# A change to a kernel

A Trainium2 kernel in raw Bass. Each change is traced through the code before it is run; then its result is given, and at the end why.

## The inputs

From the reference program:

~~~python
kernel_name = 'mk_hybrid_d1_jaxref_r8_16f0fa'
~~~

The reference program's inputs, by name, type and shape:

~~~text
L0_attn_a_x: float32 [8, 512, 128]
L0_attn_a_in_proj_w: float32 [512, 128]
L0_attn_a_sel_proj_w: float32 [2072, 128]
L0_attn_a_out_proj_w: float32 [128, 512]
L0_attn_a_A_log: float32 [8]
L0_attn_a_dt_bias: float32 [8]
L0_attn_a_rms_weight: float32 [512]
L0_attn_b_in_proj_w: float32 [384, 128]
L0_attn_b_in_proj_b: float32 [384]
L0_attn_b_out_proj_w: float32 [128, 128]
L0_attn_b_out_proj_b: float32 [128]
L0_ffn_weight: float32 [128, 128]
L0_ffn_alpha: float32 [1]
L0_ffn_bias: float32 [128]
~~~

## The kernel

This version passes the check below. Parts that the changes do not touch are left out, as marked.

~~~python
from contextlib import ExitStack
import numpy as np
import concourse.bass as bass
from concourse import mybir
F32 = mybir.dt.float32
ALU = mybir.AluOpType
ACT = mybir.ActivationFunctionType
AX = mybir.AxisListType
BF16 = mybir.dt.bfloat16
F32R = mybir.dt.float32r
P = 128
NB = 8
NC = 4
NT = NB * NC
H = 8
HH = 4
N = 128
PD = 64
D = 128
UNITS = 2 * NB
AH = 16
AD = D // AH
BIAS_Q, BIAS_KV, BIAS_F, BIAS_O = 0, 4 * D, 8 * D, 12 * D
BIAS = 16 * D
SC = 48
COS, SIN, BAND, SW, CD = 0, 8, 16, 32, 40
EPS_LN, EPS_RMS = 1e-5, 1e-6
TERNARY = 0.7
TWO_PI = 2.0 * np.pi
ROUND = 1.5 * 2.0 ** 23
WARM_STATS, WARM_NORM, WARM_SCALARS, WARM_ANGLE, WARM_LAST = 4, 1, 4, 2, 2
USES = [[("T", g), ("F", g), ("T", 2 + g), ("KV", 2 * g), ("KV", 2 * g + 1), ("Q", g),
         ("T", 4 + g), ("O", g), ("T", 6 + g), ("F", 2 + g)] for g in range(2)]
# ... lines 34 to 59 stand in the diff
    pieces.append((PLACE[name], emit, name in ENDING))
    pieces.sort(key=lambda piece: piece[0] % UNITS)
def first_chunk(c):
    return isinstance(c, int) and c == 0
def in_ending(c):
    return isinstance(c, int) and c == NC - 1
def at_span(pieces, c, k, low, high, first):
    for at, emit, ends in pieces:
        if k >= UNITS:
            if k + low <= at < k + high and not ends:
                emit(c)
        elif k + low <= at % UNITS < k + high and not (first and at >= UNITS):
            chunk = c - 1 if at >= UNITS else c
            if not (ends and in_ending(chunk)):
                emit(chunk)
def run_chunks(eng, step, pieces, before_loop=None):
    for k in range(-LEAD, UNITS):
        step(0, k, pieces, first=True)
    if before_loop is not None:
        before_loop()
    with eng.Fori(1, NC - 1) as c:
        for k in range(UNITS):
            step(c, k, pieces)
    for k in range(2 * UNITS):
        step(NC - 1, k, pieces, last=True)
def present(first, last):
# ... lines 86 to 91 stand in the diff
    return len(GSTEPS) * c + GSTEPS.index(name) + 1
def x_step(name, c):
    return len(XSTEPS) * c + XSTEPS.index(name) + 1
def half_of(use):
    return use[1] // 2 if use[0] == "KV" else use[1] % 2
def use_done(use, c):
    uses = USES[half_of(use)]
    return len(uses) * c + uses.index(use) + 1
def has_state(c, k):
    return not (isinstance(c, int) and c == NC - 1 and k >= 0)
def numbered(steps):
    return {name: at + 1 for at, name in enumerate(steps) if name is not None}
PA = numbered(["scal_w"] + [n for c in range(NC) for n in (("xn", c, 0), ("T", c, 0), ("T", c, 1))] +
              [("W", 0), ("W", 2), "a", "abs", ("W", 1), "es", "ez", "lz", "alpha", ("W", 3), "w_out", ("W", 4), "dec", "cd", "suf",
               "rows_a", "rows", "mean", "sin", "packed", ("W", 6), ("W", 7)])
PV = numbered(["even", ("bn", 0), ("aggr", 0), ("bn", 1), ("aggr", 1), ("xn", 0, 1), ("bn", 2), ("aggr", 2), ("xn", 1, 1),
               ("bn", 3), ("aggr", 3), ("xn", 2, 1), ("scal", 0, 0), ("scal", 0, 1), ("xn", 3, 1), ("scal", 1, 0), ("scal", 1, 1),
# ... lines 109 to 111 left out
PP = numbered(["scal_w"] + [n for c in range(NC) for n in ([("T", c, 0), ("T", c, 1)] + ([("W", 0), ("W", 2)] if c == NC - 1 else []) +
                                                           [("scal", c, 0), ("scal", c, 1)])] +
              [("W", g) for g in (1, 3, 5, 4)] + ["phi", "cums", "rows", "shifts", ("W", 6), ("W", 7)])
PG = numbered([n for c in range(NC) for n in (("ve", c), ("mean", c), ("rs", c), ("sh", c))] +
              ["rms", "above", "below", "tern"])
TV = numbered([("q", 0), ("q", 1), ("s", 0), ("q", 2), ("s", 1), ("s", 2), ("s", 3), ("max", 0), ("sub", 0), ("q", 4), ("s", 4),
               ("sum", 0), ("rec", 0), ("wp", 0), ("w", 0), ("v", 0), ("v", 1), ("q", 5), ("s", 5), ("q", 6), ("s", 6), ("s", 7),
               ("max", 1), ("sub", 1), ("ao", 0), ("st", 0), ("mv", 0), ("ao", 1), ("st", 1), ("mv", 1),
               ("sum", 1), ("rec", 1), ("wp", 1), ("w", 1), ("v", 5), ("v", 6), ("v", 7), ("a", 6), ("a", 7), ("h", 6), ("h", 7),
               ("xn", 0), ("xn", 1), ("ao", 2), ("st", 2), ("mv", 2), ("ao", 3), ("st", 3), ("mv", 3),
               ("af", 0), ("af", 1), ("xn", 2), ("xn", 3), ("af", 2), ("af", 3)])
# ... lines 123 to 132 left out
def hybrid_block(nc, x, in_w, sel_w, out_w, a_log, dt_bias, rms_w, qkv_w, qkv_b, ob_w, ob_b, f_w, f_alpha, f_b, out):
    ctx = ExitStack()
    with ctx:
        def sb(name, shape):
            return ctx.enter_context(nc.sbuf_tensor(name, shape, F32))
        def sem(name):
            return ctx.enter_context(nc.semaphore(name))
# ... lines 140 to 178 left out
        small = sb("small", [P, 24, NT * H])
# ... lines 180 to 197 left out
        ks = area[:, 0:1024].rearrange("p (s e) -> p s e", s=NB)
        vals = area[:, 2048:3072].rearrange("p (e r) -> p e r", r=NB)
        vals_last = area[:, 2048:3072].rearrange("p (r e) -> p r e", r=NB)
        xres = area[:, 3072:4096].rearrange("p (s d) -> p s d", s=NB)
        xn = area[:, 4096:5120].rearrange("p (s d) -> p s d", s=NB)
        xnT_f = area[:, 5120:6144].rearrange("p (s d) -> p s d", s=NB)
        prod = area[:, 6144:8192].rearrange("p (k e) -> p k e", k=2)
        att = area[:, 8192:9216]
        att_s = att.rearrange("p (s h r) -> p s h r", s=NB, r=NB)
        amax = sb("amax", [P, NB, AH])
        asum = sb("asum", [P, NB, AH])
# ... lines 209 to 244 left out
        w_last = sb("w_last", [P, 3, AH * NB])
        wide = [turned[:, 1024 * k:1024 * k + 1024] for k in range(4)] + [prod[:, 0], prod[:, 1]] + arow
# ... lines 247 to 249 left out
        ld_x = [sem(f"ld_x{c}") for c in range(NC)]
        ld_scal, ld_sel, ld_w, ld_small = sem("ld_scal"), sem("ld_sel"), sem("ld_w"), sem("ld_small")
        ld_bias, bias_in, bias_split = sem("ld_bias"), sem("bias_in"), sem("bias_split")
        consts = sem("consts")
        pv, pg, pa, pp = sem("pro_vector"), sem("pro_gpsimd"), sem("pro_scalar"), sem("pro_tensor")
        rows_stored = sem("rows_stored")
        xT_first, xT_stored, xh_act, xl_dve = sem("xT_first"), sem("xT_stored"), sem("xh_act"), sem("xl_dve")
        packed_done = sem("packed_done")
        xt_in, sct_in = [sem("xt_in0"), sem("xt_in1")], [sem("sct_in0"), sem("sct_in1")]
        arow_in, drow_in = [sem("arow_in0"), sem("arow_in1")], [sem("drow_in0"), sem("drow_in1")]
        b_pe, c_pe, u_pe, tb_pe, tc_pe, g_pe = (sem(n) for n in ("b_pe", "c_pe", "u_pe", "tb_pe", "tc_pe", "g_pe"))
        y_pe, s_pe, o_pe = sem("y_pe"), sem("s_pe"), sem("o_pe")
        l_dve, m_dve, yi_dve, y_dve = (sem(n) for n in ("l_dve", "m_dve", "yi_dve", "y_dve"))
# ... lines 263 to 271 stand in the diff
            return ps[:, k, :]
        def half(g):
            return slice(4 * g, 4 * g + 4)
        def pair(p):
            return slice(2 * p, 2 * p + 2)
        bank_of = [7, 3, 0, 2, 7, 4, 7, 3]
# ... lines 278 to 283 stand in the diff
        def _(sp):
            sp.dma_start(scal_raw, sel_w[2 * H * N + 3 * H - P:2 * H * N + 3 * H, :]).then_inc(ld_scal, 16)
            for c in range(NC):
                sp.dma_start(x_all[:, NB * c:NB * (c + 1), :], x_rows[c]).then_inc(ld_x[c], 16)
            def spread(v, n):
                return v.unsqueeze(0).broadcast_to([P, n])
            smalls = [(dtb[:], spread(dt_bias, H)), (alog[:], spread(a_log, H)),
                      (alpha_c[:], spread(f_alpha, 1))]
            for dst, src in smalls:
                sp.dma_start(dst, src).then_inc(ld_small, 16)
            with nc.allow_non_contiguous_dma("four columns of weights"):
                sp.dma_start(rms_c[:], rms_w.rearrange("(j p) -> p j", p=P)).then_inc(ld_small, 16)
            sp.dma_start(bias_row[0:3], qkv_b.rearrange("(r d) -> r d", d=D)).then_inc(ld_bias, 16)
            sp.dma_start(bias_row[3:4], f_b.unsqueeze(0)).then_inc(ld_bias, 16)
            sp.dma_start(bias_row[4:5], ob_b.unsqueeze(0)).then_inc(ld_bias, 16)
# ... lines 299 to 301 left out
            for dst, src in [(in_raw, in_w.rearrange("(r p) d -> p r d", p=P)), (out_raw, out_w),
                             (qkv_raw, qkv_w.rearrange("(r p) d -> p r d", p=P)), (ob_raw, ob_w), (f_raw, f_w)]:
                sp.dma_start(dst, src).then_inc(ld_w, 16)
# ... lines 305 to 315 left out
            def spread_bias(k):
                sp.wait_ge(bias_split, 5)
                for at, n, j, row in ((BIAS_Q, 1, 0, 0), (BIAS_KV, 2, 0, 1), (BIAS_KV, 2, 1, 2), (BIAS_F, 1, 0, 3), (BIAS_O, 1, 0, 4)):
                    sp.dma_start(bias3[k:k + 1, at:at + 4 * D].rearrange("o (r n d) -> o r n d", n=n, d=D)[:, :, j],
                                 bias_parts[k][row:row + 1].unsqueeze(1).broadcast_to([1, 4 // n, D])).then_inc(bias_in, 16)
            sp.wait_ge(pa, PA["rows"])
# ... lines 322 to 324 left out
            def tile_loads(c, b):
# ... lines 326 to 331 left out
                sp.dma_start(arow[i2], alpha_of_tile[tile].unsqueeze(0)
                             .broadcast_to([P, H * P])).then_inc(arow_in[i2], 16)
# ... lines 334 to 338 left out
                rows = decay_of_tile[tile]
                for k in range(2):
                    sp.dma_start(drow[i2][64 * k:64 * k + 64].rearrange("p (r t) -> p r t", t=P),
                                 rows[k].unsqueeze(0).broadcast_to([64, 4, P])).then_inc(drow_in[i2], 16)
# ... lines 343 to 360 left out
        def f_alone(use, c):
            name = use[0] + str(use[1])
            return isinstance(c, int) and c == NC - 1 and PLACE[name] >= UNITS
# ... lines 364 to 368 left out
        def q_bank(g):
            return bank(BK_F[g])
        def by_row(a):
            return a.rearrange("p (r e) -> p r e", r=NB)
# ... lines 373 to 377 left out
        def query_of(row):
            return row.unsqueeze(1).broadcast_to([P, NB, D])
        def weights_of(row):
            return row.unsqueeze(2).broadcast_to([P, NB * AH, AD])
# ... lines 382 to 386 left out
        def _(pool):
            def select(t, src, base, mult, step, op, fill):
                return pool.affine_select(out=t, in_=src, compare_op=op, fill=fill, base=base,
# ... lines 390 to 411 left out
            for c in range(NC):
                pool.wait_ge(pv, PV["aggr", c])
                start_tick(pool.tensor_scalar(rstd4[:, c], mv4[:, c, :, 1], 1.0, EPS_LN, ALU.mult, ALU.add), ("ve", c))
# ... lines 415 to 420 left out
            for g in range(2):
                pool.memset(ones3[:, P // 2 * g:P // 2 * (g + 1)], 1.0).then_inc(rows_free[g], 16)
# ... lines 423 to 441 left out
            def rotate(dst, by_cos, by_sin):
                out, zc, zs = (a.rearrange("p (h j n) -> p j h n", h=HH, j=2) for a in (dst, by_cos, by_sin))
                pool.tensor_tensor(out[:, 0], zc[:, 0], zs[:, 1], ALU.subtract)
                return pool.tensor_tensor(out[:, 1], zc[:, 1], zs[:, 0], ALU.add)
# ... lines 446 to 452 left out
            def band_of(c, k):
# ... lines 454 to 458 left out
                mask = bandm[:].rearrange("p (a k) -> p a k", k=2).unsqueeze(1).broadcast_to([P, HH, P // 2, 2])
                vals = scalars(c, k)[:, BAND + 2 * HH * h:BAND + 2 * HH * (h + 1)].rearrange("p (h k) -> p h k", k=2)
                pool.tensor_tensor(band[h].rearrange("p (h a k) -> p h a k", h=HH, k=2), mask,
                                  vals.unsqueeze(2).broadcast_to([P, HH, P // 2, 2]), ALU.mult).then_inc(band_pool, 1)
# ... lines 463 to 467 left out
            def weigh_u(c, k):
# ... lines 469 to 475 left out
                w = scalars(c, k)[:, SW + HH * h:SW + HH * h + HH].unsqueeze(2).broadcast_to([P, HH, PD])
# ... lines 477 to 479 left out
            def rms_root(c, g):
                rr = rr_f[:, half(g)]
                pool.wait_ge(o_dve, NB * c + 4 * g + 4)
                pool.tensor_tensor(rr, oraw[:, half(g), D], eps_rms[:, half(g)], ALU.add).then_inc(f_g[g], 1)
                pool.wait_ge(f_g[g], g_step("ms", c))
                pool.tensor_tensor(rr, rr, mhalf[:, half(g)], ALU.pow).then_inc(f_g[g], 1)
            def ln_root(c, k, g):
                rs = rs_f[:, half(g)]
                pool.wait_ge(f_v[g], v_step(f"var{k}", c))
                pool.tensor_tensor(rs, mv_f[:, half(g), 1], eps_ln[:, half(g)], ALU.add).then_inc(f_g[g], 1)
                pool.tensor_scalar(sh_f[:, half(g)], mv_f[:, half(g), 0], -1.0, 0.0, ALU.mult, ALU.add).then_inc(f_g[g], 1)
                pool.wait_ge(f_g[g], g_step(f"ve{k}", c))
# ... lines 492 to 498 stand in the diff
                    place(pieces, f"rs{k}:{g}", lambda c, k=k, g=g: ln_root(c, k, g))
            def step(c, k, pieces, first=False, last=False):
                ok = present(first, last)
                if k % 2 == 0:
                    if ok(k - 1) and has_state(c, k - 1):
                        weigh_u(c, k - 1)
                    at_span(pieces, c, k, 0, 0.25, first)
                    if ok(k, 1):
                        add_c(c, k)
                    at_span(pieces, c, k, 0.25, 0.417, first)
                    if ok(k) and has_state(c, k):
                        weigh_u(c, k)
# ... lines 511 to 535 left out
            def scores_of(s):
                pool.wait_ge(ta, TA["qc", s // 4])
                tick(pool.tensor_tensor(by_row(wide[s]), query_of(q_last[:, s // 4, :]), ks, ALU.mult), ("q", s))
            def values_of(s):
                pool.wait_ge(tv, TV["wp", s // 4])
                tick(pool.tensor_tensor(wide[s].rearrange("p (x d) -> p x d", d=AD), weights_of(w_last[:, s - 2, :]),
                                        vals_last.rearrange("p r (h d) -> p (r h) d", d=AD), ALU.mult), ("v", s))
            def root_of(p):
                rs = rs_f[:, pair(p)]
                pool.wait_ge(tv, TV["mv", p])
                tick(pool.tensor_tensor(rs, mv_f[:, pair(p), 1], eps_ln[:, pair(p)], ALU.add), ("ve", p))
                pool.wait_ge(tg, TG["ve", p])
                tick(pool.tensor_tensor(rs, rs, mhalf[:, pair(p)], ALU.pow), ("rs", p))
            for g in range(2):
                pool.wait_ge(f_q[g], 2 * NC)
# ... lines 551 to 561 left out
        def _(act):
            def evac(dst, src):
                return act.activation(dst, src, ACT.Copy)
# ... lines 565 to 571 left out
            def x_high(c, b):
                act.wait_ge(xt_in[b % 2], 16 * (NB // 2 * c + b // 2 + 1))
                after(act, c_pe, 2 * (NB * c + b) - 2)
                evac(xt_hi[b % 2], xt[b % 2]).then_inc(xh_act, 1)
            def high_part(g):
                act.wait_ge(pp, PP["W", g])
                hi = w_sel_hi[:, 512 * g:512 * g + 512] if g < 4 else w_in_hi[:]
                tick(evac(hi, bank(bank_of[g])), ("W", g))
            act.wait_ge(pp, PP["scal_w"])
            tick(evac(w_scal[:], bank(0)[:, 0:P]), "scal_w")
            for c in range(NC):
# ... lines 583 to 587 left out
                tick(last, ("xn", c, 0))
                for g in range(2):
                    act.wait_ge(pp, PP["T", c, g])
                    at = NB * c + 4 * g
                    tick(evac(xnT[:, at:at + 4, :].rearrange("p j t -> p (j t)"), bank(1 + g)), ("T", c, g))
# ... lines 593 to 619 left out
            act.wait_ge(pp, PP["rows"])
            tick(evac(rows_sb[:, 0, :, 1:P], bank(4)[:, 0:2 * P].rearrange("p (k t) -> p k t", k=2)[:, :, 1:P]), "rows_a")
            tick(evac(rows_sb[:, 1, :, :], bank(4)[:, 2 * P:4 * P].rearrange("p (k t) -> p k t", k=2)), "rows")
# ... lines 623 to 628 left out
            def u_out(c, k):
# ... lines 630 to 634 left out
                evac(u_nat[i2], bank(BK_M)).then_inc(u_act, 1)
            def b_turn(c, k, part):
                h, i2, n = k % 2, (k // 2) % 2, UNITS * c + k
                if part == 0:
# ... lines 639 to 642 left out
                for q in (2 * part, 2 * part + 1):
                    for dst, at in ((bc, COS), (bs, SIN)):
                        last = act.activation(dst[h][:, N * q:N * q + N], bank(BK_B)[:, N * q:N * q + N], ACT.Copy,
                                              scale=scalars(c, k)[:, at + HH * h + q:at + HH * h + q + 1])
                if part == 1:
                    last.then_inc(bs_act, 1)
            def c_turn(c, k, part):
                h, i2, n = k % 2, (k // 2) % 2, UNITS * c + k
                if part == 0:
# ... lines 652 to 655 left out
                for q in (2 * part, 2 * part + 1):
                    for dst, at in ((cc_, COS), (cs, SIN)):
                        last = act.activation(dst[h][:, N * q:N * q + N], bank(BK_C)[:, N * q:N * q + N], ACT.Copy,
                                              scale=scalars(c, k)[:, at + HH * h + q:at + HH * h + q + 1])
                if part == 1:
                    last.then_inc(c_act, 1)
            def bT_out(c, k):
# ... lines 663 to 665 left out
                evac(bT[h], bank(BK_T)).then_inc(bT_act, 1)
            def cT_out(c, k):
# ... lines 668 to 670 left out
                evac(cT[h], bank(BK_T)).then_inc(cT_act, 1)
# ... lines 672 to 677 left out
            def f_T_out(c, t):
                act.wait_ge(f_pe[t % 2], use_done(("T", t), c))
                evac(xnT_f[:, half(t % 2), :].rearrange("p j t -> p (j t)"), f_bank(("T", t), c)).then_inc(f_T[t % 2], 1)
# ... lines 681 to 685 left out
            def f_kv_out(c, q):
                after(act, f_red, 2 * NB * c)
                act.wait_ge(f_pe[q // 2], use_done(("KV", q), c))
                rows = f_bank(("KV", q), c).rearrange("p (s e) -> p s e", s=2)
                if in_ending(c) and q >= 2:
                    if q == 2:
                        act.wait_ge(f_pe[0], use_done(("Q", 0), c))
                        end_tick(evac(q_last[:, 0, :], q_bank(0)[:, 3 * D:4 * D]), ("qc", 0))
                    evac(ks[:, 2 * q:2 * q + 2, :], rows[:, :, 0:D]).then_inc(f_q[1], 1)
                    return
                evac(ks[:, 2 * q:2 * q + 2, :], rows[:, :, 0:D])
                if in_ending(c):
                    evac(vals_last[:, 2 * q:2 * q + 2, :], rows[:, :, D:2 * D]).then_inc(f_q[0], 1)
                    return
                evac(vals[:, :, 2 * q:2 * q + 2].rearrange("p e s -> p s e"), rows[:, :, D:2 * D]).then_inc(f_q[q // 2], 1)
            def f_norm(c, k, g):
                act.wait_ge(f_g[g], g_step(f"sh{k}", c))
# ... lines 703 to 708 stand in the diff
                act.activation(q_bank(g), rows, ACT.Exp, scale=float(AD) ** -0.5).then_inc(f_exp[g], 1)
            pieces = []
            for g in range(2):
                for k in range(3):
                    place(pieces, f"xn{k}:{g}", lambda c, k=k, g=g: f_norm(c, k, g))
            for t in range(8):
                place(pieces, f"tout{t}", lambda c, t=t: f_T_out(c, t))
            for q in range(NB // 2):
                place(pieces, f"kvout{q}", lambda c, q=q: f_kv_out(c, q))
            def f_load(c, g):
                act.wait_ge(rows_free[g], 16 * c + 16)
                act.dma_start(xres[:, half(g)], x_rows[c][:, half(g)]).then_inc(fx_in[g], 16)
            def f_store(c, g):
# ... lines 722 to 727 stand in the diff
            def step(c, k, pieces, first=False, last=False):
                ok = present(first, last)
                if k % 2 == 0:
                    at_span(pieces, c, k, 0, 0.125, first)
                    if ok(k + 1, 1):
                        b_turn(c, k + 1, 0)
                    if ok(k):
                        bT_out(c, k)
                    at_span(pieces, c, k, 0.125, 0.25, first)
                    if ok(k + 1, 1):
                        b_turn(c, k + 1, 1)
                    at_span(pieces, c, k, 0.25, 0.333, first)
                    if ok(k + 1, 1):
# ... lines 741 to 781 left out
            tick(evac(w_qkv[:], bank(bank_of[6])[:, 0:3 * D]), ("W", 6))
            act.wait_ge(pp, PP["W", 7])
            tick(evac(w_of[:].rearrange("p k d -> p (k d)"), bank(bank_of[7])[:, 0:2 * D]), ("W", 7))
            run_chunks(act, step, pieces)
            for q in range(2, 4):
                rows = f_bank(("KV", q), NC - 1).rearrange("p (s e) -> p s e", s=2)
                last = evac(vals_last[:, 2 * q:2 * q + 2, :], rows[:, :, D:2 * D])
            end_tick(last, "V")
            act.wait_ge(f_pe[1], use_done(("Q", 1), NC - 1))
            end_tick(evac(q_last[:, 1, :], q_bank(1)[:, 3 * D:4 * D]), ("qc", 1))
            def exp_of(g):
                act.wait_ge(tv, TV["sub", g])
                end_tick(act.activation(q_bank(g), att[:, 4 * P * g:4 * P * (g + 1)], ACT.Exp, scale=float(AD) ** -0.5), ("e", g))
            def turned_out(name, p, at):
                act.wait_ge(tp, TP[name, p])
                end_tick(evac(xnT_f[:, pair(p), :].rearrange("p j t -> p (j t)"), acc_bank[p][:, at:at + 2 * P]), (name, p))
# ... lines 798 to 805 left out
            for g in range(2):
                act.wait_ge(rows_free[g], 16 * NC)
        @block.vector
        def _(dve):
# ... lines 810 to 820 left out
            tick(dve.tensor_reduce(even[:], ident[:].rearrange("p (a k) -> p k a", k=2), AX.X, ALU.add), "even")
# ... lines 822 to 829 left out
            def normalised(c):
# ... lines 831 to 835 left out
                tick(last, ("xn", c, 1))
            def scalars_out(c, g):
                dve.wait_ge(pp, PP["scal", c, g])
                at = NB * c + 4 * g
                tick(dve.tensor_copy(scal[:, at:at + 4, :],
# ... lines 841 to 864 left out
            per_head = dtb[:].unsqueeze(1).broadcast_to([P, NT, H])
            tick(dve.tensor_tensor(tiles(Z), scal[:, :, 0:8], per_head, ALU.add), None, True)
# ... lines 867 to 869 left out
            tick(dve.tensor_scalar(TMP, ES, 1.0, None, ALU.add), None, True)
# ... lines 871 to 873 left out
            tick(dve.tensor_tensor(DT, RZ, LZ, ALU.add), "dt", True)
            tick(dve.tensor_tensor(tiles(V), tiles(DT), scal[:, :, 16:24], ALU.mult), "v")
            dve.wait_ge(pa, PA["a"])
            per_head = a_pos[:].unsqueeze(1).broadcast_to([P, NT, H])
            tick(dve.scalar_tensor_tensor(tiles(NLA), tiles(DT), -1.0, per_head, ALU.mult, ALU.mult), "nla")
            tick(dve.tensor_scalar(OM, LAM, -1.0, 1.0, ALU.mult, ALU.add))
# ... lines 880 to 882 left out
            tick(dve.tensor_scalar(R1, bank(0)[:, 0:NT * H], 1.0 / TWO_PI, ROUND, ALU.mult, ALU.add), None, True)
            tick(dve.tensor_scalar(R1, R1, -ROUND, None, ALU.add), None, True)
            tick(dve.scalar_tensor_tensor(PHI, R1, -c1, bank(0)[:, 0:NT * H], ALU.mult, ALU.add), "phi_read", True)
            tick(dve.scalar_tensor_tensor(R2, R1, -c2, PHI, ALU.mult, ALU.add), None, True)
            tick(dve.scalar_tensor_tensor(PHI, R1, -c3, R2, ALU.mult, ALU.add), None, True)
# ... lines 888 to 890 left out
            tick(dve.tensor_scalar(R2, R2, -1.0, float(np.pi / 2), ALU.mult, ALU.add), "red")
# ... lines 892 to 900 left out
            for k in range(2):
                tick(dve.scalar_tensor_tensor(pairs[:, :, :, k], tiles(DIF), even[:, k:k + 1], tiles(TMP), ALU.mult, ALU.add),
                     "band" if k == 1 else None)
            low_part(4)
            tick(dve.tensor_tensor(G1, GAM, bank(5)[:, 0:NT * H], ALU.add), None, True)
            dve.wait_ge(pa, PA["suf"])
            tick(dve.tensor_tensor(packed[:, :, SW:SW + H], tiles(G1), tiles(SUF), ALU.mult), "packed")
            for g in range(2):
                dve.wait_ge(rows_free[g], 16)
# ... lines 910 to 912 left out
            def scan(c, k):
# ... lines 914 to 917 left out
                dve.tensor_tensor_scan(lmat[h], arow[i2][:, HH * P * h:HH * P * (h + 1)], band[h], 0.0,
                                       ALU.mult, ALU.add).then_inc(l_dve, 1)
# ... lines 920 to 925 left out
            def y_of(c, k, inter):
# ... lines 927 to 931 left out
                if inter:
# ... lines 933 to 936 left out
                    dve.tensor_tensor(dst, bank(BK_Y)[:, 0:2 * P], yinter[:], ALU.add).then_inc(y_dve, 1)
                else:
                    dve.tensor_copy(dst, bank(BK_Y)[:, 0:2 * P]).then_inc(y_dve, 1)
            def state_of(c, k):
# ... lines 941 to 950 left out
                for q in range(HH):
                    last = dve.scalar_tensor_tensor(st[:, q], st[:, q], scalars(c, k)[:, CD + HH * h + q:CD + HH * h + q + 1], own[:, q],
                                                    ALU.mult, ALU.add)
                last.then_inc(s_dve, 1)
            def y_sum(c, b):
# ... lines 956 to 958 left out
                dve.tensor_reduce(ysum[:], ysq[:].rearrange("p (t j) -> p t j", j=4), AX.X, ALU.add).then_inc(q_dve, 1)
# ... lines 960 to 962 left out
            def f_x1(c, g):
                dve.wait_ge(f_g[g], g_step("rr", c))
                dve.wait_ge(fx_in[g], 16 * c + 16)
                for q in range(4 * g, 4 * g + 4):
                    last = dve.scalar_tensor_tensor(xres[:, q], oraw[:, q, 0:D], rr_f[:, q:q + 1], xres[:, q], ALU.mult, ALU.add)
                last.then_inc(f_x[g], 1)
            def f_var(c, k, g):
                dve.wait_ge(f_x[g], x_step(XSTEPS[k], c))
                for s in range(4 * g, 4 * g + 4):
                    last = dve.bn_stats(stats_f[:, s], xres[:, s])
                last.then_inc(f_v[g], 1)
                dve.wait_ge(f_v[g], v_step(f"stats{k}", c))
                dve.memset(carrier[:], 0.0)
                for s in range(4 * g, 4 * g + 4):
                    last = dve.bn_aggr(mv_f[:, s], stats_f[:, s])
                last.then_inc(f_v[g], 1)
            def f_add(c, what):
                g = what[1] % 2
                dve.wait_ge(f_pe[g], use_done(what, c))
# ... lines 982 to 1013 stand in the diff
                dve.tensor_reduce(amax[:, half(g)], rows, AX.X, ALU.max).then_inc(f_v[g], 1)
                dve.wait_ge(f_v[g], v_step("max", c))
                dve.tensor_tensor(rows, rows, amax[:, half(g)].unsqueeze(3).broadcast_to([P, 4, AH, NB]), ALU.subtract).then_inc(f_v[g], 1)
            def f_norms(c, g):
                dve.wait_ge(f_exp[g], c + 1)
# ... lines 1019 to 1029 stand in the diff
                place(pieces, f"x1:{g}", lambda c, g=g: f_x1(c, g))
                for k in range(3):
                    place(pieces, f"var{k}:{g}", lambda c, k=k, g=g: f_var(c, k, g))
                place(pieces, f"softmax:{g}", lambda c, g=g: f_softmax(c, g))
                place(pieces, f"norms:{g}", lambda c, g=g: f_norms(c, g))
# ... lines 1035 to 1042 stand in the diff
                if k % 2 == 0:
                    at_span(pieces, c, k, 0, 0.075, first)
                    if ok(k - 1):
                        weigh_scores(c, k - 1)
                    at_span(pieces, c, k, 0.075, 0.175, first)
                    if ok(k + 2, 1):
                        x_low(c, (k + 2) // 2)
                    at_span(pieces, c, k, 0.175, 0.65, first)
                    if ok(k - 1) and has_state(c, k - 1):
                        state_of(c, k - 1)
                    at_span(pieces, c, k, 0.65, 0.775, first)
                    if ok(k - 1):
                        y_of(c, k - 1, not first or k - 1 >= FIRST_INTER)
# ... lines 1056 to 1085 left out
            def scores_of(s):
                end_tick(dve.tensor_tensor(by_row(wide[s]), query_of(q_bank(s // 4)[:, D * (s % 4):D * (s % 4) + D]), ks, ALU.mult), ("q", s))
            def sum_scores(s):
# ... lines 1089 to 1092 left out
                end_tick(dve.tensor_reduce(att_s[:, s].rearrange("p h r -> p r h"), wide[s].rearrange("p (r h d) -> p r h d", r=NB, d=AD),
                                           AX.X, ALU.add), ("s", s))
            def shift_of(g):
                rows = att_s[:, half(g)]
                dve.wait_ge(tv, TV["s", 4 * g + 3])
                end_tick(dve.tensor_reduce(amax[:, half(g)], rows, AX.X, ALU.max), ("max", g))
                dve.wait_ge(tv, TV["max", g])
                end_tick(dve.tensor_tensor(rows, rows, amax[:, half(g)].unsqueeze(3).broadcast_to([P, 4, AH, NB]), ALU.subtract), ("sub", g))
            def weights_into(dst, g, at, n):
                rows = q_bank(g)[:, AH * NB * at:AH * NB * (at + n)].rearrange("p (s h r) -> p s h r", s=n, r=NB)
                return dve.tensor_tensor(dst.rearrange("p s (r h) -> p s h r", r=NB), rows,
                                         asum[:, 4 * g + at:4 * g + at + n].unsqueeze(3).broadcast_to([P, n, AH, NB]), ALU.mult)
            def weights(g):
                dve.wait_ge(ta, TA["e", g])
                end_tick(dve.tensor_reduce(asum[:, half(g)], q_bank(g).rearrange("p (s h r) -> p s h r", s=4, r=NB), AX.X, ALU.add), ("sum", g))
                dve.wait_ge(tv, TV["sum", g])
                end_tick(dve.reciprocal(asum[:, half(g)], asum[:, half(g)]), ("rec", g))
                dve.wait_ge(tv, TV["rec", g])
# ... lines 1111 to 1117 left out
            def values_of(s):
                dve.wait_ge(tv, TV["w", s // 4])
                row = w_bank[s // 4][:, AH * NB * (s % 4):AH * NB * (s % 4 + 1)]
                end_tick(dve.tensor_tensor(wide[s].rearrange("p (x d) -> p x d", d=AD), weights_of(row),
                                           vals_last.rearrange("p r (h d) -> p (r h) d", d=AD), ALU.mult), ("v", s))
            def fold(s, n, before, name):
                dve.wait_ge(tv, TV[before, s])
                end_tick(dve.tensor_tensor(wide[s][:, 0:n], wide[s][:, 0:n], wide[s][:, n:2 * n], ALU.add), (name, s))
            def add_to_x(p, src, of, name):
                dve.wait_ge(tp, TP[of, p])
                rows = xres[:, pair(p), :].rearrange("p j d -> p (j d)")
                end_tick(dve.tensor_tensor(rows, src[:, 0:2 * D], rows, ALU.add), (name, p))
# ... lines 1130 to 1140 left out
            def norm_of(p):
                dve.wait_ge(tg, TG["rs", p])
                for s in range(2 * p, 2 * p + 2):
                    last = dve.tensor_scalar(xn[:, s], xres[:, s], mv_f[:, s, 0:1], rs_f[:, s:s + 1], ALU.subtract, ALU.mult)
                end_tick(last, ("xn", p))
            for g in range(2):
                dve.wait_ge(f_q[g], 2 * NC)
# ... lines 1148 to 1159 left out
            weights(0)
# ... lines 1161 to 1171 left out
            weights(1)
# ... lines 1173 to 1190 left out
        def _(pe):
# ... lines 1192 to 1197 left out
            def turn(k, src, into=0):
                for q, s in enumerate(src):
# ... lines 1200 to 1214 left out
            col, total = slice(0, NT * H), NT * H
            def turn_weights(g):
                tick(turn(bank_of[g], groups[g]), ("W", g))
            for c in range(NC):
                for g in range(2):
                    pe.wait_ge(pv if g else pa, (PV if g else PA)["xn", c, g])
# ... lines 1221 to 1243 left out
            def project_b(c, k):
# ... lines 1245 to 1247 left out
                at = HH * N * h
                three_passes(i2, bank(BK_B), w_sel_hi[:, at:at + HH * N], w_sel_lo[:, at:at + HH * N], b_pe)
            def project_c(c, k):
# ... lines 1251 to 1253 left out
                at = HH * N * (2 + h)
                three_passes(i2, bank(BK_C), w_sel_hi[:, at:at + HH * N], w_sel_lo[:, at:at + HH * N], c_pe)
# ... lines 1256 to 1281 left out
            tick(turn(4, [DEC[:, 0:P], DEC[:, P:2 * P]], 2 * P), "rows")
# ... lines 1283 to 1319 left out
            def outputs(c, k, inter):
# ... lines 1321 to 1325 left out
                for q in range(HH):
                    rows, at = slice(64 * (q % 2), 64 * (q % 2) + 64), P * (q // 2)
                    last = pe.matmul(bank(BK_Y)[rows, at:at + P], u_nat[i2][:, PD * (HH * h + q):PD * (HH * h + q + 1)],
                                     mmat[h][:, P * q:P * q + P], start=True, stop=True)
                if inter:
                    after(pe, s_dve, n - UNITS + 1)
                    for q in range(HH):
                        rows, at = slice(64 * (q % 2), 64 * (q % 2) + 64), 2 * P + P * (q // 2)
                        last = pe.matmul(bank(BK_Y)[rows, at:at + P], state[:, b, PD * (HH * h + q):PD * (HH * h + q + 1)],
                                         cT[h][:, P * q:P * q + P], start=True, stop=True)
                last.then_inc(y_pe, 1)
            def states(c, k):
# ... lines 1338 to 1340 left out
                for q in range(HH):
                    at = 2 * P * (q // 2) + 64 * (q % 2)
                    last = pe.matmul(bank(BK_G)[:, at:at + P], bn[h][:, N * q:N * q + N],
# ... lines 1344 to 1352 left out
            def f_free(c, use):
                g = half_of(use)
                m = USES[g].index(use)
# ... lines 1356 to 1358 left out
                if what == "T":
                    pe.wait_ge(f_T[g], 4 * c + q // 2 + 1)
                elif what == "KV":
                    pe.wait_ge(f_q[g], 2 * c + q % 2 + 1)
                elif what == "Q":
                    pe.wait_ge(f_v[g], v_step("onorm", c))
                else:
                    pe.wait_ge(f_x[g], x_step("attn" if what == "O" else f"ffn{q // 2}", c))
            def f_turn(c, t):
                g, norm = t % 2, ["xn0", "xn1", "onorm", "xn2"][t // 2]
                f_free(c, ("T", t))
                if f_alone(("T", t), c):
                    for name in ("stats", "var"):
                        pe.wait_ge(f_v[g], v_step(name + norm[2], c))
                        keep_warm(WARM_LAST, BK_T)
                if norm == "onorm":
                    pe.wait_ge(f_v[g], v_step(norm, c))
                else:
                    pe.wait_ge(f_n[g], 3 * c + int(norm[2]) + 1)
                turn(BK_F[g], [xn[:, 4 * g + q, :] for q in range(4)]).then_inc(f_pe[g], 1)
            def f_project(c, use):
# ... lines 1380 to 1384 left out
                at = BIAS_O if what == "O" else BIAS_F
                pe.matmul(f_bank(use, c), ones3[:], bias3[:, at:at + 4 * D], start=True, stop=False)
# ... lines 1387 to 1390 left out
                last.then_inc(f_pe[g], 1)
            def f_kv(c, q):
# ... lines 1393 to 1398 left out
                last.then_inc(f_pe[q // 2], 1)
            def f_query(c, g):
                if not in_ending(c):
                    f_free(c, ("Q", g))
                pe.matmul(q_bank(g), ones3[:], bias3[:, BIAS_Q:BIAS_Q + 4 * D], start=True, stop=False)
                for r in range(4):
                    last = pe.matmul(q_bank(g)[:, D * r:D * r + D], xnT_f[:, 4 * g + r, :], w_qkv[:, 0:D], start=False, stop=(r == 3))
                last.then_inc(f_pe[g], 1)
            pieces = []
            for what, q in USES[0] + USES[1]:
                if what == "T":
                    place(pieces, f"T{q}", lambda c, q=q: f_turn(c, q))
                elif what == "KV":
                    place(pieces, f"KV{q}", lambda c, q=q: f_kv(c, q))
                elif what == "Q":
                    place(pieces, f"Q{q}", lambda c, q=q: f_query(c, q))
                else:
                    place(pieces, f"{what}{q}", lambda c, what=what, q=q: f_project(c, (what, q)))
# ... lines 1417 to 1476 left out
            def add_rows(p, s, n):
# ... lines 1478 to 1481 left out
                at = P * (s % 2)
                for r in range(n):
                    last = pe.matmul(acc_bank[p][:, at:at + P], wide[s][:, D * r:D * r + D], ident[:], start=(r == 0), stop=(r == n - 1))
# ... lines 1485 to 1489 left out
            def bias_of(dst, at):
                pe.matmul(dst[:, 0:2 * D], ones3[:], bias3[:, at:at + 2 * D], start=True, stop=False)
# ... lines 1492 to 1497 left out
            def turn_pair(p):
                pe.wait_ge(tv, TV["xn", p])
                end_tick(turn_to(acc_bank[p], p), ("t", p))
            def turn_to(dst, p):
                for s in range(2):
                    last = pe.transpose(dst[:, 2 * P + P * s:2 * P + P * s + P], xn[:, 2 * p + s, :], ident[:])
# ... lines 1504 to 1548 left out
~~~

## The check

Each version is built for the chip and then run in the instruction-level simulator with its race detector on. The run must end, and the outputs must be finite and agree with the reference within bounds. A version can fail by a data race, a semaphore race, a deadlock, NaN or inf, wrong values, a read of memory that it has not written, or a refusal by the build. The simulator fills memory that was never written with NaN and refuses most reads of bytes that still belong to an earlier tile. The race detector takes semaphore waits and drains, with what follows from them, as order. Queue order serves between TensorE's matmuls and transposes, except in the row-tile case below; on another engine it does not order a compute instruction's write after an earlier compute instruction's read, whatever the distance. It also counts as data races, when nothing orders them, two engines on one PSUM bank and 32-partition quadrant, reads included; two matmuls from different row tiles of one tiling mode into one bank and quadrant; and two Pool instructions in which different Q7 cores both read or both write the same 16 partitions, the cores being counted from each operand's start partition. A wait on an engine's compute instruction covers its earlier compute instructions. Most reads of SBUF or PSUM bytes last written under another tensor's name are refused, padding included.

## Change 1, to the kernel above

~~~diff
--- before.py
+++ after.py
@@ -34,26 +34,26 @@
 VSTEPS = ["stats0", "var0", "stats1", "var1", "max", "sub", "sum", "rec", "onorm", "stats2", "var2"]
 GSTEPS = ["ms", "rr"] + [f"{n}{k}" for k in range(3) for n in ("ve", "nm", "rs", "sh")]
 XSTEPS = ["x1", "ffn0", "attn", "ffn1"]
-PLACE = {"rr:0": 10.583, "load:0": 12.708, "x1:0": 14.425, "var0:0": 14.875, "rs0:0": 15.333, "xn0:0": 15.647,
+PLACE = {"qcopy:1": 22.2, "qcopy:0": 20.6, "rr:0": 10.583, "load:0": 12.708, "x1:0": 14.425, "var0:0": 14.875, "rs0:0": 15.333, "xn0:0": 15.647,
          "tout0": 15.824, "T0": 15.952, "F0": 16.176, "addF0": 16.5, "var1:0": 16.525, "rs1:0": 16.667,
          "load:1": 17.353, "rr:1": 17.833, "xn1:0": 18.083, "x1:1": 18.3, "T2": 18.588, "tout2": 18.667,
          "var0:1": 18.725, "xn0:1": 18.75, "rs0:1": 18.833, "tout1": 19.176, "kvout0": 19.235, "KV0": 19.286,
          "T1": 19.524, "addF1": 19.68, "var1:1": 19.72, "F1": 19.762, "KV1": 19.81, "kvout1": 20.042,
          "rs1:1": 20.167, "xn1:1": 20.208, "tout3": 20.292, "Q0": 20.353, "kvout2": 20.417, "T3": 20.471,
          "kvout3": 20.875, "KV2": 20.882, "KV3": 21.048, "prod0": 21.24, "prod1": 21.28, "red0": 21.44,
-         "red1": 22.05, "Q1": 22.059, "prod2": 22.1, "prod3": 22.35, "red2": 22.55, "red3": 22.575,
+         "red1": 22.05, "Q1": 22.059, "prod2": 22.1, "prod3": 21.3, "red2": 22.55, "red3": 22.575,
          "softmax:0": 22.8, "exp:0": 22.833, "norms:0": 23.8, "prod4": 23.88, "prod5": 23.96, "red4": 24.225,
-         "red5": 24.25, "prod6": 24.45, "prod7": 24.475, "tout4": 24.625, "red6": 24.675, "red7": 24.7,
+         "red5": 24.25, "prod6": 24.2, "prod7": 24.3, "tout4": 24.625, "red6": 24.675, "red7": 24.7,
          "onorm:0": 24.85, "prod8": 24.95, "prod9": 24.975, "T4": 25.095, "O0": 25.333, "red8": 25.48,
-         "prod10": 25.56, "addO0": 25.76, "var2:0": 26.275, "red9": 26.375, "prod11": 26.4, "xn2:0": 26.5,
+         "prod10": 25.56, "addO0": 25.76, "var2:0": 26.275, "red9": 26.375, "prod11": 22.9, "xn2:0": 26.5,
          "rs2:0": 26.5, "tout6": 26.542, "red10": 26.6, "red11": 26.625, "softmax:1": 26.75, "T6": 26.824,
          "F2": 27.19, "exp:1": 27.294, "addF2": 27.32, "prod12": 27.6, "prod13": 27.84, "red12": 28.125,
-         "red13": 28.15, "norms:1": 28.325, "store:0": 28.458, "prod14": 28.825, "prod15": 28.925,
+         "red13": 28.15, "norms:1": 28.325, "store:0": 28.458, "prod14": 28.0, "prod15": 28.1,
          "red14": 29.04, "red15": 29.08, "onorm:1": 29.12, "T5": 29.619, "O1": 29.667, "tout5": 29.706,
          "addO1": 30.025, "var2:1": 30.2, "rs2:1": 30.333, "xn2:1": 30.917, "T7": 31.429, "tout7": 31.471,
          "addF3": 31.64, "F3": 31.857, "store:1": 31.941}
 ENDING = {f"{n}{m}" for m in range(2 * NB) for n in ("prod", "red")}
-ENDING |= {f"{n}:{g}" for g in range(2) for n in ("softmax", "exp", "norms", "onorm", "var2", "rs2", "xn2", "store")}
+ENDING |= {f"{n}:{g}" for g in range(2) for n in ("qcopy", "softmax", "exp", "norms", "onorm", "var2", "rs2", "xn2", "store")}
 ENDING |= {f"{n}{t}" for t in range(4, 8) for n in ("T", "tout")}
 ENDING |= {f"{n}{w}{g + at}" for g in range(2) for n in ("", "add") for w, at in (("O", 0), ("F", 2))}
 def place(pieces, name, emit):
@@ -86,6 +86,8 @@
     return lambda unit, start=0: not (first and unit < start or last and unit >= UNITS)
 FIRST_INTER = UNITS - 1
 LEAD = 2
+ON_GPSIMD = [3, 6, 7, 11, 14, 15]
+ON_VECTOR = [m for m in range(2 * NB) if m not in ON_GPSIMD]
 def v_step(name, c):
     return len(VSTEPS) * c + VSTEPS.index(name) + 1
 def g_step(name, c):
@@ -263,9 +265,9 @@
         s_dve, q_dve, o_dve = (sem(n) for n in ("s_dve", "q_dve", "o_dve"))
         bs_act, c_act, bT_act, cT_act, u_act, ysq_act = (sem(n) for n in ("bs_act", "c_act", "bT_act", "cT_act", "u_act", "ysq_act"))
         band_pool, bn_pool, cn_pool, wu_pool = sem("band_pool"), sem("bn_pool"), sem("cn_pool"), sem("wu_pool")
-        f_red, f_prod = sem("f_red"), sem("f_prod")
-        fx_in, rows_free, f_pe, f_q, f_T, f_x, f_exp, f_v, f_g, f_n = ([sem(f"{n}{g}") for g in range(2)] for n in (
-            "fx_in", "rows_free", "f_pe", "f_q", "f_T", "f_x", "f_exp", "f_v", "f_g", "f_n"))
+        f_red, f_prod, g_prod = sem("f_red"), sem("f_prod"), sem("g_prod")
+        fx_in, rows_free, f_pe, f_q, f_T, f_x, f_exp, f_v, f_g, f_n, f_row, f_weights = ([sem(f"{n}{g}") for g in range(2)] for n in (
+            "fx_in", "rows_free", "f_pe", "f_q", "f_T", "f_x", "f_exp", "f_v", "f_g", "f_n", "f_row", "f_weights"))
         tv, ta, tp, tg, out_done = (sem(n) for n in ("end_vector", "end_scalar", "end_tensor", "end_gpsimd", "out_done"))
         block = ctx.enter_context(nc.Block())
         def bank(k):
@@ -278,6 +280,10 @@
         scal_bank = [(3, 4), (5, 6)]
         (Z, AZ, EZ, LZ, RZ, DT, ES, LAM, OM, GAM, DEL, V, NLA, ALPHA, BETA, SPARE, PHI, R1, R2, DEC, SUF, G1, DIF, TMP) = (
             small[:, k, :] for k in range(24))
+        g_area = small[:].rearrange("p a b -> p (a b)")
+        g_ring = [g_area[:, 1024 * k:1024 * k + 1024] for k in range(2)]
+        q_row = [g_area[:, 2048 + D * g:2048 + D * (g + 1)] for g in range(2)]
+        w_pair = [g_area[:, 2304 + 2 * P * g:2304 + 2 * P * (g + 1)] for g in range(2)]
         def tiles(a):
             return a.rearrange("p (j h) -> p j h", h=H)
         @block.sync
@@ -492,7 +498,24 @@
                 pool.tensor_tensor(rs, rs, mhalf[:, half(g)], ALU.pow).then_inc(f_g[g], 1)
                 pool.wait_ge(f_g[g], g_step(f"rs{k}", c))
                 pool.tensor_tensor(sh_f[:, half(g)], sh_f[:, half(g)], rs, ALU.mult).then_inc(f_g[g], 1)
+            def f_product(c, m):
+                g, at = m // NB, ON_GPSIMD.index(m)
+                if at >= 2:
+                    pool.wait_ge(f_red, 2 * NB * c + ON_GPSIMD[at - 2] + 1)
+                if m % NB < 4:
+                    for part in range(2):
+                        pool.wait_ge(f_q[part], 2 * c + 2)
+                    pool.wait_ge(f_row[g], c + 1)
+                    pool.tensor_tensor(by_row(g_ring[at % 2]), query_of(q_row[g]), ks, ALU.mult).then_inc(g_prod, 1)
+                else:
+                    pool.wait_ge(f_weights[g], c + 1)
+                    weights = w_pair[g][:, P * (m % 4 - 2):P * (m % 4 - 1)].rearrange("p (h r) -> p h r", r=NB)
+                    pool.tensor_tensor(g_ring[at % 2].rearrange("p (h d r) -> p h d r", r=NB, d=AD),
+                                       weights.unsqueeze(2).broadcast_to([P, AH, AD, NB]),
+                                       vals.rearrange("p (h d) r -> p h d r", d=AD), ALU.mult).then_inc(g_prod, 1)
             pieces = []
+            for m in ON_GPSIMD:
+                place(pieces, f"prod{m}", lambda c, m=m: f_product(c, m))
             for g in range(2):
                 place(pieces, f"rr:{g}", lambda c, g=g: rms_root(c, g))
                 for k in range(3):
@@ -703,6 +726,9 @@
                 for s in range(4 * g, 4 * g + 4):
                     last = act.activation(xn[:, s], xres[:, s], ACT.Identity, bias=sh_f[:, s:s + 1], scale=rs_f[:, s:s + 1])
                 last.then_inc(f_n[g], 1)
+            def f_query_row(c, g):
+                act.wait_ge(f_pe[g], use_done(("Q", g), c))
+                evac(q_row[g], q_bank(g)[:, 3 * D:4 * D]).then_inc(f_row[g], 1)
             def f_softmax_exp(c, g):
                 act.wait_ge(f_v[g], v_step("sub", c))
                 rows = att[:, 4 * P * g:4 * P * (g + 1)]
@@ -722,6 +748,7 @@
                 act.wait_ge(f_x[g], x_step("ffn1", c))
                 act.dma_start(out_rows[c][:, half(g)], xres[:, half(g)]).then_inc(rows_free[g], 16)
             for g in range(2):
+                place(pieces, f"qcopy:{g}", lambda c, g=g: f_query_row(c, g))
                 place(pieces, f"exp:{g}", lambda c, g=g: f_softmax_exp(c, g))
                 place(pieces, f"load:{g}", lambda c, g=g: f_load(c, g))
                 place(pieces, f"store:{g}", lambda c, g=g: f_store(c, g))
@@ -982,32 +1009,33 @@
                 rows = xres[:, half(g), :].rearrange("p j d -> p (j d)")
                 dve.tensor_tensor(rows, f_bank(what, c), rows, ALU.add).then_inc(f_x[g], 1)
             def f_product(c, m):
-                g, q = m // NB, m % 4
-                if m >= 2:
-                    dve.wait_ge(f_red, 2 * NB * c + m - 1)
+                g, q, at = m // NB, m % 4, ON_VECTOR.index(m)
+                if at >= 2:
+                    dve.wait_ge(f_red, 2 * NB * c + ON_VECTOR[at - 2] + 1)
                 if m % NB < 4:
                     for part in range(2):
                         dve.wait_ge(f_q[part], 2 * c + 2)
-                    dve.wait_ge(f_pe[g], use_done(("Q", g), c))
-                    dve.tensor_tensor(prod[:, m % 2].rearrange("p (r e) -> p r e", r=NB),
-                                      q_bank(g)[:, D * q:D * q + D].unsqueeze(1).broadcast_to([P, NB, D]), ks,
-                                      ALU.mult).then_inc(f_prod, 1)
+                    dve.wait_ge(f_row[g], c + 1)
+                    dve.tensor_tensor(by_row(prod[:, at % 2]), query_of(q_bank(g)[:, D * q:D * q + D]), ks, ALU.mult).then_inc(f_prod, 1)
                 else:
                     dve.wait_ge(f_exp[g], c + 1)
                     weights = q_bank(g)[:, AH * NB * q:AH * NB * (q + 1)].rearrange("p (h r) -> p h r", r=NB)
-                    dve.tensor_tensor(prod[:, m % 2].rearrange("p (h d r) -> p h d r", r=NB, d=AD),
+                    dve.tensor_tensor(prod[:, at % 2].rearrange("p (h d r) -> p h d r", r=NB, d=AD),
                                       weights.unsqueeze(2).broadcast_to([P, AH, AD, NB]),
                                       vals.rearrange("p (h d) r -> p h d r", d=AD), ALU.mult).then_inc(f_prod, 1)
             def f_reduce(c, m):
                 s = 4 * (m // NB) + m % 4
-                dve.wait_ge(f_prod, 2 * NB * c + m + 1)
+                if m in ON_GPSIMD:
+                    dve.wait_ge(g_prod, len(ON_GPSIMD) * c + ON_GPSIMD.index(m) + 1)
+                    src = g_ring[ON_GPSIMD.index(m) % 2]
+                else:
+                    dve.wait_ge(f_prod, len(ON_VECTOR) * c + ON_VECTOR.index(m) + 1)
+                    src = prod[:, ON_VECTOR.index(m) % 2]
                 if m % NB < 4:
-                    dve.tensor_reduce(att_s[:, s].rearrange("p h r -> p r h"),
-                                      prod[:, m % 2].rearrange("p (r h d) -> p r h d", r=NB, d=AD),
+                    dve.tensor_reduce(att_s[:, s].rearrange("p h r -> p r h"), src.rearrange("p (r h d) -> p r h d", r=NB, d=AD),
                                       AX.X, ALU.add).then_inc(f_red, 1)
                 else:
-                    dve.tensor_reduce(xn[:, s, :], prod[:, m % 2].rearrange("p (e r) -> p e r", r=NB),
-                                      AX.X, ALU.add).then_inc(f_red, 1)
+                    dve.tensor_reduce(xn[:, s, :], src.rearrange("p (e r) -> p e r", r=NB), AX.X, ALU.add).then_inc(f_red, 1)
             def f_softmax(c, g):
                 rows = att_s[:, half(g)]
                 dve.wait_ge(f_red, 2 * NB * c + NB * g + 4)
@@ -1019,11 +1047,16 @@
                 dve.tensor_reduce(asum[:, half(g)], q_bank(g).rearrange("p (s h r) -> p s h r", s=4, r=NB), AX.X, ALU.add).then_inc(f_v[g], 1)
                 dve.wait_ge(f_v[g], v_step("sum", c))
                 dve.reciprocal(asum[:, half(g)], asum[:, half(g)]).then_inc(f_v[g], 1)
+                dve.wait_ge(f_v[g], v_step("rec", c))
+                dve.tensor_tensor(w_pair[g].rearrange("p (s r) -> p s r", r=NB), q_bank(g)[:, 2 * P:4 * P].rearrange("p (s r) -> p s r", r=NB),
+                                  asum[:, 4 * g + 2:4 * g + 4].rearrange("p s h -> p (s h)").unsqueeze(2).broadcast_to([P, 2 * AH, NB]),
+                                  ALU.mult).then_inc(f_weights[g], 1)
             def f_onorm(c, g):
                 dve.wait_ge(f_red, 2 * NB * c + NB * g + NB)
                 dve.wait_ge(f_v[g], v_step("rec", c))
-                rows = xn[:, half(g)].rearrange("p s (h d) -> p (s h) d", d=AD)
-                dve.tensor_tensor(rows, rows, asum[:, half(g)].rearrange("p s h -> p (s h)").unsqueeze(2).broadcast_to([P, 4 * AH, AD]),
+                two_tiles = slice(4 * g, 4 * g + 2)
+                rows = xn[:, two_tiles].rearrange("p s (h d) -> p (s h) d", d=AD)
+                dve.tensor_tensor(rows, rows, asum[:, two_tiles].rearrange("p s h -> p (s h)").unsqueeze(2).broadcast_to([P, 2 * AH, AD]),
                                   ALU.mult).then_inc(f_v[g], 1)
             pieces = []
             for g in range(2):
@@ -1035,8 +1068,9 @@
                 place(pieces, f"onorm:{g}", lambda c, g=g: f_onorm(c, g))
             for what in (("F", 0), ("F", 1), ("O", 0), ("O", 1), ("F", 2), ("F", 3)):
                 place(pieces, f"add{what[0]}{what[1]}", lambda c, what=what: f_add(c, what))
+            for m in ON_VECTOR:
+                place(pieces, f"prod{m}", lambda c, m=m: f_product(c, m))
             for m in range(2 * NB):
-                place(pieces, f"prod{m}", lambda c, m=m: f_product(c, m))
                 place(pieces, f"red{m}", lambda c, m=m: f_reduce(c, m))
             def step(c, k, pieces, first=False, last=False):
                 ok = present(first, last)
~~~

### Trace

1. The diff, hunk by hunk.
- `PLACE`: adds `qcopy:0` 20.6 and `qcopy:1` 22.2; moves prod3 to 21.3, prod6 to 24.2, prod7 to 24.3, prod11 to 22.9, prod14 to 28.0 and prod15 to 28.1. `ENDING` gains `qcopy`.
- `ON_GPSIMD = [3, 6, 7, 11, 14, 15]`; `ON_VECTOR` holds the other ten.
- Semaphores: `g_prod`, `f_row0/1`, `f_weights0/1`.
- Views of `small`: `g_ring` (two of 1024 floats), `q_row` (two of 128), `w_pair` (two of 256).
- Pool: new `f_product`, placed for the six products.
- ScalarE: `f_query_row` copies the fourth query row from `q_bank(g)` into `q_row[g]`.
- VectorE: `f_product` uses ring index `at`; `f_reduce` chooses its source; `f_norms` also writes `w_pair`; `f_onorm` covers two tiles per half; products are placed from `ON_VECTOR` only.

2. Space and bytes of the new views. `small` is 24 × 256 = 6144 floats per partition. `g_ring` takes 0–2047, `q_row` 2048–2303 and `w_pair` 2304–2815, so everything fits. These alias Z through LAM, then OM, GAM and DEL, under the same tensor name. Before first reads, `q_row` is written by `f_query_row` (awaited through `f_row`), `w_pair` by `f_norms` (through `f_weights`), and ring slots by the Pool product itself (through `g_prod`). Some prologue readers of those slots are left out. The loop's scalars come from `packed`, stored and reloaded after the prologue arithmetic, so a late reader is not indicated.

3. Operand legality. The Pool operands are `g_ring`, `q_row`, `w_pair`, `ks` and `vals`, all SBUF. That respects the Trainium skill's PSUM page, which bars GpSimd from PSUM. In `f_norms` the new multiply reads `q_bank(g)` from PSUM and `asum` from SBUF: one PSUM tensor input, which that page permits. Shapes are [P, 32, 8] on each side. All operands start at partition 0, so each Q7 core stays on its own partitions.

4. Do ScalarE and VectorE collide on the query bank? `f_query_row` waits for `use_done(("Q", g), c)`, copies, then increments `f_row[g]`. The VectorE score products now wait `dve.wait_ge(f_row[g], c + 1)` before reading the same bank. The exponential's write comes later through `sub`. PE reuse of the bank still waits for `onorm`, which follows the new weight multiply on VectorE. That bank is ordered.

5. The VectorE ring. Indices: 0→0, 1→1, 2→2, 4→3, 5→4, 8→5, 9→6, 10→7, 12→8, 13→9. Waits in chunk 0: prod2 for red0 (`f_red` ≥ 1), prod4 for red1 (2), prod5 for red2 (3), prod8 for red4 (5), prod9 for red5 (6), prod10 for red8 (9), prod12 for red9 (10), prod13 for red10 (11). By `PLACE`, each reduce precedes its waiting product on VectorE: for example red1 22.05 before prod4 23.88, and red9 26.375 before prod12 27.6. Reduces run in numeric order, so the `f_red` counts match their names. This side is sound.

6. The Pool ring's waits. With `at = ON_GPSIMD.index(m)`:
- prod3, at 0, slot 0: no ring wait.
- prod6, at 1, slot 1: no ring wait.
- prod7, at 2, slot 0: waits for red3, `f_red` ≥ 16c + 4.
- prod11, at 3, slot 1: `ON_GPSIMD[1] + 1` = 7, so `f_red` ≥ 16c + 7, which is red6.
- prod14, at 4: red7. prod15, at 5: red11.

Across chunks, ScalarE's `after(act, f_red, 2 * NB * c)` precedes the key rows that prod3 awaits, so the previous chunk's slots are free.

7. Does Pool issue its products in the order that ring index assumes? `pieces.sort(key=lambda piece: piece[0] % UNITS)` orders by place. On Pool: prod3 5.3, prod11 6.9, prod6 8.2, prod7 8.3, prod14 12.0, prod15 12.1. Every one of these places lies between 16 and 32, so `at_span` emits all of them for the same chunk, `c - 1`. The intended list order is 3, 6, 7, 11. The emitted order is 3, 11, 6, 7. Some of Pool's spans in `step` are left out, but steps run k = 6 before k = 8, so their bounds cannot restore the list order.

8. First trip: `Fori` at c = 1, product chunk 0.
- k = 5: Pool prod3 waits `f_q` ≥ 2 twice and `f_row[0]` ≥ 1. kvout3 is placed at 20.875 and qcopy:0 at 20.6, so it proceeds and `g_prod` becomes 1.
- VectorE: prod0, prod1, red0, red1, prod2, red2 bring `f_red` to 3. red3 waits `g_prod` ≥ 1, which holds, and `f_red` becomes 4.
- k = 6, place 6.9: Pool reaches prod11 and executes `pool.wait_ge(f_red, 7)`. `f_red` is at most 4 here, or 6 later.
- VectorE goes on as far as its other inputs allow: softmax:0, norms:0 (raising `f_weights[0]`), prod4, prod5, red4 with `f_prod` ≥ 4, red5 with `f_prod` ≥ 5. `f_red` can reach 6.
- red6: `dve.wait_ge(g_prod, 2)`. `g_prod` is still 1, because its next increment belongs to prod11, which is blocked.

9. Can anything else break that? `f_red` is incremented only in `f_reduce` on VectorE, and seven increments in chunk 0 need red6. `g_prod` is incremented only by Pool products, and the second in Pool order is prod11. Pool therefore waits for red6, while red6 waits for prod11's increment. If another Pool piece stalls VectorE before red6, because Pool is stuck at place 6.9, the hang merely comes earlier. The cycle depends on no timing.

10. Remaining placements. prod6 at 24.2 awaits norms:0 at 23.8, and prod7 awaits red3 at 22.575: no trouble by themselves. prod14 at 28.0 awaits norms:1 at 28.325. Pool would pause there, before `add_c(c, 12)`, while VectorE passes red12 and red13, which need `f_prod` only; the printed lines show no second cycle.

11. Is a race met earlier? Before the stall the new accesses are `q_row` writes, the ring write by prod3, the `w_pair` write and bank reads ordered through `f_row`. The `q_row` rewrite in the next chunk follows ScalarE's wait on all earlier reduces. Nothing printed leaves one of them unordered.

12. Weighing. The Pool ring's reuse wait assumes list order, while prod11's place 22.9 puts it ahead of prod6 and prod7. That is a certain circular wait between Pool and VectorE in the first product chunk. Hidden prologue readers of `small` remain a small possibility of an earlier race. The forecast is a deadlock.

Verdict before the run: it deadlocks (chance of passing: 3 in 100).

### Result

The version deadlocked.

~~~text
DeadlockException: Deadlock detected!
simulate(): machine quiescent with 5 timeline(s) still parked — deadlock:
  Core 0: DVE waits for PL, PL waits for DVE.
  The program has branches, so an instruction said to be still to come may never run.
  Core 0: DVE is stuck at I-4532 (EventSemaphore, just before kernel.py:945): band_pool (Sem152) is 23 and must be >= 24. PL I-912 (TensorTensor, kernel.py:467) adds 1 on each pass of its loop, and PL is stuck in that loop at I-1070; 30 more instructions would add to it.
  Core 0: PL is stuck at I-1070 (EventSemaphore, just before kernel.py:509): f_red (Sem156) is 4 and must be >= 7. DVE I-4466 (TensorReduce, kernel.py:1035) adds 1 on each pass of its loop, and DVE is stuck in that loop at I-4532; 31 more instructions would add to it.
  Core 0: SP is stuck at I-8866 (FusedRegOps, just before kernel.py:338): l_dve (Sem139) is 23 and must be >= 24. DVE I-4267 (TensorScalarPtr, kernel.py:945) adds 1 on each pass of its loop, and DVE is stuck in that loop at I-4532; 30 more instructions would add to it.
  Core 0: PE is stuck at I-7165 (EventSemaphore, just before kernel.py:1234): cn_pool (Sem154) is 23 and must be >= 24. PL I-880 (TensorTensor, kernel.py:451) adds 1 on each pass of its loop, and PL is stuck in that loop at I-1070; 31 more instructions would add to it.
  Core 0: ACT is stuck at I-2626 (EventSemaphore, just before kernel.py:587): tc_pe (Sem134) is 23 and must be >= 24. PE I-6685 (Matmult, kernel.py:1234) adds 1 on each pass of its loop, and PE is stuck in that loop at I-7165; 31 more instructions would add to it.
~~~

## Trying a fix

Steps 7 to 9 found this fault. Pool's line, `f_red` is 4 and must be >= 7, is prod11 at place 22.9 waiting for red6, whose prod6 Pool issues later. prod14 at 28.0 likewise stands ahead of norms:1 at 28.325. Reordering `ON_GPSIMD` would make prod7 wait for red11, so the places need mending.

~~~diff
--- before.py
+++ after.py
@@ -46,8 +46,8 @@
          "red5": 24.25, "prod6": 24.2, "prod7": 24.3, "tout4": 24.625, "red6": 24.675, "red7": 24.7,
          "onorm:0": 24.85, "prod8": 24.95, "prod9": 24.975, "T4": 25.095, "O0": 25.333, "red8": 25.48,
-         "prod10": 25.56, "addO0": 25.76, "var2:0": 26.275, "red9": 26.375, "prod11": 22.9, "xn2:0": 26.5,
+         "prod10": 25.56, "addO0": 25.76, "var2:0": 26.275, "red9": 26.375, "prod11": 25.3, "xn2:0": 26.5,
          "rs2:0": 26.5, "tout6": 26.542, "red10": 26.6, "red11": 26.625, "softmax:1": 26.75, "T6": 26.824,
          "F2": 27.19, "exp:1": 27.294, "addF2": 27.32, "prod12": 27.6, "prod13": 27.84, "red12": 28.125,
-         "red13": 28.15, "norms:1": 28.325, "store:0": 28.458, "prod14": 28.0, "prod15": 28.1,
+         "red13": 28.15, "norms:1": 28.325, "store:0": 28.458, "prod14": 28.6, "prod15": 28.65,
          "red14": 29.04, "red15": 29.08, "onorm:1": 29.12, "T5": 29.619, "O1": 29.667, "tout5": 29.706,
          "addO1": 30.025, "var2:1": 30.2, "rs2:1": 30.333, "xn2:1": 30.917, "T7": 31.429, "tout7": 31.471,
~~~

Pool now issues 3, 6, 7, 11, 14, 15, as `ON_GPSIMD` lists them. prod11 follows red6 at 24.675 and precedes red11 at 26.625; prod14 and prod15 follow norms:1 and precede red14 at 29.04. Every count stays as it was. The remaining risks are a cycle through left-out parts of the Pool and tensor steps, and a left-out prologue reader of `small` that races with the ring. A pass is likely. Chance of passing: 80 in 100.

The patched version passed the check.

The run confirms the build with prod11 after prod6 and prod7; it was not run on a chip. The patch cures the circular wait without changing a count. It gives up prod11's early start, moved from 22.9 to 25.3. A third ring slot alone would not serve: the `g_prod` counts also follow `ON_GPSIMD`, so red6 would take prod11's increment for prod6's. With `ON_GPSIMD` put in issue order as well, prod7 would wait for red3 instead of red11.

"`likewise`" is wrong: norms:1 is VectorE's, not queued behind prod14, and no cycle was shown there. Moving prod14 and prod15 was not tested alone.

## Why change 1 failed

The deciding rule comes from the code: a wait must not need an increment queued behind it on the same engine. Before the change all sixteen products ran on VectorE in numeric order, and each ring wait named a reduce two products back that the same queue had already issued.

A chip would hang as well, since the waits are unsatisfiable there; the Trainium skill's hang page names that cause.

The trace in hindsight. Steps 6 to 9 decided it, with step 7's sorted order as the key. The cycle named in step 9 holds, and step 9 also allowed that VectorE could stall sooner, which is what happened.

One detail of step 8 did not come about: "`f_red` can reach 6". VectorE parked on a band that Pool had still to issue, before red4.

Step 2's prologue readers of `small` and step 6's `after` helper rested on left-out lines. The patched version keeps both rings and every offset in `small`, and passed. Step 10's view of prod14 at 28.0 is not tested by the patched version, which moves that product to 28.6.

To carry over. When products move to another engine with a ring indexed by list position, sort their placement values modulo the period and check that the issue order equals the list order. Then check that each reuse wait names a consumer that needs nothing queued behind that wait, directly or through another engine's queue.
